# A change to a kernel

A Trainium2 kernel in raw Bass. Each change is traced through the code before it is run; then its result is given, and at the end why.

## The inputs

From the reference program:

~~~python
kernel_name = 'mk_dlrm_tower_d1_rec_r8_547c8e'
~~~

The reference program's inputs, by name, type and shape:

~~~text
r_bottom_output: float32 [512, 128]
ids: int32 [512, 26]
tbl_0: float32 [125000, 128]
tbl_1: float32 [1000, 128]
tbl_2: float32 [1000, 128]
tbl_3: float32 [12500, 128]
tbl_4: float32 [1000, 128]
tbl_5: float32 [12500, 128]
tbl_6: float32 [12500, 128]
tbl_7: float32 [12500, 128]
tbl_8: float32 [1250, 128]
tbl_9: float32 [12500, 128]
tbl_10: float32 [12500, 128]
tbl_11: float32 [12500, 128]
tbl_12: float32 [1250, 128]
tbl_13: float32 [1250, 128]
tbl_14: float32 [12500, 128]
tbl_15: float32 [1250, 128]
tbl_16: float32 [1000, 128]
tbl_17: float32 [1000, 128]
tbl_18: float32 [1000, 128]
tbl_19: float32 [1250, 128]
tbl_20: float32 [1000, 128]
tbl_21: float32 [1000, 128]
tbl_22: float32 [1250, 128]
tbl_23: float32 [1250, 128]
tbl_24: float32 [1000, 128]
tbl_25: float32 [1000, 128]
W_top1: float32 [479, 512]
b_top1: float32 [512]
W_top2: float32 [512, 256]
b_top2: float32 [256]
W_top3: float32 [256, 1]
~~~

## The kernel

This version passes the check below.

~~~python
from contextlib import ExitStack
import concourse.bass as bass
from concourse import mybir
F32 = mybir.dt.float32
F32R = mybir.dt.float32r
I32 = mybir.dt.int32
I16 = mybir.dt.int16
ALU = mybir.AluOpType
ACT = mybir.ActivationFunctionType
B = 512
D = 128
TABLES = 26
NF = TABLES + 1
LANES = 128
TILES = B // LANES
Q = 4
QP = 32
FP = 28
U = LANES // Q
LOOKED_UP = [1, 2, 4, 8, 16, 17, 18, 12, 20, 21, 24, 25]
LONG = [8, 12]
NL = len(LOOKED_UP)
GATHERED = [i for i in range(TABLES) if i not in LOOKED_UP]
NG = len(GATHERED)
SLOTS = [i + 1 for i in GATHERED + LOOKED_UP] + [0]
GROUP = 4
GROUPS = [range(a, min(a + GROUP, NG)) for a in range(0, NG, GROUP)]
TURNS = len(GROUPS)
FIRST_TILES = 3
KP = 128
KCS = (8, 10)
MAX_KC = max(KCS)
MAX_HALF = MAX_KC // 2
DELTAS = NF // 2
ZG = 9
ZC = NF // ZG
ZK = ZG * DELTAS
H1, H2 = 512, 256
M1, M2 = H1 // 128, H2 // 128
UNIT = 16
UNITS = U // UNIT
BANKS = 2
GPS = 2
TOP = 4
LOOK = 4
WARM_UP = 3
WARM_ON = 2
OH_RING = 4
PARTS = 2
PART = B // PARTS
HL_RING = 2
LAST = TILES - 1
RAW_RING = 4
FIRST = 4
FAR_RING = 3
SECOND = (4, 6, 8)
def group(t, g):
    slots = GROUPS[g]
    return range(slots[0], NG + 1) if g == TURNS - 1 and t >= FIRST_TILES else slots
def looked_up(j):
    return FIRST_TILES * LANES if j == 0 else B
def slot_of(j):
    return NG + j
def chunks(j):
    return KCS[1] if LOOKED_UP[j] in LONG else KCS[0]
def work_order():
    order = []
    behind = {2: (0, 0), 3: (0, 1), 5: (0, 2), 6: (0, 3), 7: (1, 0), 8: (1, 1)}
    order += [("compare", 0, 0)]
    for j in range(NL - 2):
        order += [("compare", j + 1, 0), ("look", j, 0)]
        if j in behind:
            order.append(("turn", *behind[j]))
    order.append(("compare", NL - 1, 0))
    order += [("part", NL - 2, 0), ("turn", 1, 2), ("part", NL - 2, 1), ("part", NL - 1, 0), ("turn", 1, 3),
              ("part", NL - 1, 1), ("bottom", 0, 0), ("bottom", 0, 1), ("gram", 0, (0, 12)), ("turn", 2, 0),
              ("part", NL - 2, 2), ("part", NL - 2, 3), ("gram", 0, (12, 32)), ("turn", 2, 1), ("part", NL - 1, 2),
              ("part", NL - 1, 3), ("gram", 1, (0, 12)), ("pairs", 0, 0), ("bottom", 1, 0), ("turn", 2, 2), ("l1", 0, 0),
              ("l1", 0, 1), ("gram", 1, (12, 32)), ("bottom", 1, 1), ("l1", 0, 2), ("l1", 0, 3), ("turn", 2, 3),
              ("l2", 0, 0), ("pairs", 1, 0), ("gram", 2, (0, 12)), ("turn", 3, 0), ("l1", 1, 0), ("bottom", 2, 0),
              ("gram", 2, (12, 16)), ("turn", 3, 1), ("l1", 1, 1), ("l1", 1, 2), ("gram", 2, (16, 32)), ("l1", 1, 3),
              ("l2", 1, 0), ("turn", 3, 2), ("bottom", 2, 1), ("turn", 3, 3), ("pairs", 2, 0), ("gram", 3, (0, 20)),
              ("l1", 2, 0), ("l1", 2, 1), ("l1", 2, 2), ("gram", 3, (20, 32)), ("l1", 2, 3), ("l2", 2, 0),
              ("pairs", 3, 0), ("bottom", 3, 0), ("bottom", 3, 1), ("l1", 3, 0), ("l1", 3, 1), ("l1", 3, 2),
              ("l1", 3, 3), ("l2", 3, 0), ("l2", 3, 1), ("columns", 0, 0), ("l3", 3, 0)]
    return order
ORDER = work_order()
USES = [s for s in ORDER if s[0] in ("turn", "pairs", "l2", "columns", "l3")]
def bank(step, i, part=0):
    return USES.index((step, i, part)) % BANKS
def top_bank(n):
    return GPS + (n + 2) % TOP
def look_bank(j):
    return (j - NL + 2) % LOOK
def spread_bank(j):
    return LOOK + j if j < 2 else look_bank(j)
def part_bank(j, samples):
    return look_bank(j) + 2 * samples
def paired(j):
    return j % 2 == 1
def by_act(j):
    return 2 if j in SECOND else 1
def act_made(j):
    return sum(by_act(i) for i in range(j))
def turn_count(t, g):
    return TURNS * t + g + 1
def tower(nc, bottom, ids, ids_t, ids_16, tables, looked, w1, b1, w2, b2, b2_row, w3, w3_row, out):
    ctx = ExitStack()
    with ctx:
        def sb(name, shape, dt=F32):
            return ctx.enter_context(nc.sbuf_tensor(name, shape, dt))
        def sem(name):
            return ctx.enter_context(nc.semaphore(name))
        with (nc.sbuf_tensor("ids_b", [128, NL - FIRST, B], I16) as ids_b, nc.sbuf_tensor("far", [KP, FAR_RING, B], F32) as far,
              nc.sbuf_tensor("away", [KP, B], F32) as away, nc.sbuf_tensor("idt_h", [NL, B], I16) as idt_h,
              nc.sbuf_tensor("idt_i", [NL, B], I32) as idt_i, nc.sbuf_tensor("idt", [128, B], F32R) as idt,
              nc.sbuf_tensor("pick", [128, FIRST], F32R) as pick):
            pass
        pairs = sb("pairs", [128, 2, NF - 1 + DELTAS, QP])
        zt = sb("zt", [ZK, 2, ZC, LANES])
        h1 = sb("h1", [128, 2, M1, LANES])
        h2 = sb("h2", [128, M2, LANES])
        biased = sb("biased", [128, H2])
        weighted = sb("weighted", [128, H2])
        z = sb("z", [128, NF * DELTAS])
        y = sb("y", [128, LAST])
        y_rows = sb("y_rows", [LAST, LANES])
        y_last = sb("y_last", [1, LANES])
        ids_sb = sb("ids_sb", [128, TILES * TABLES], I32)
        bot = sb("bot", [128, B])
        rows = sb("rows", [128, TILES, NG + 1, D])
        emb = sb("emb", [128, TILES, LANES, FP])
        raw = sb("raw", [KP, RAW_RING, MAX_KC * D])
        hi = sb("hi", [KP, HL_RING, MAX_KC * D], F32R)
        lo = sb("lo", [KP, HL_RING, MAX_KC * D], F32R)
        onehot = sb("onehot", [KP, OH_RING, MAX_HALF, B], F32R)
        row_i = sb("row_i", [KP, 1], I32)
        scrap = sb("scrap", [KP, 1])
        neg_row = sb("neg_row", [KP, 1])
        neg_second = sb("neg_second", [KP, 1])
        ident = sb("ident", [128, 128])
        w1z = sb("w1z", [ZK, ZC, H1])
        w1b = sb("w1b", [128, H1])
        w2_sb = sb("w2_sb", [128, M1, H2])
        w3_sb = sb("w3_sb", [128, M2])
        b1_sb = sb("b1_sb", [128, M1])
        b2_sb = sb("b2_sb", [128, M2])
        w3_rows = sb("w3_rows", [128, H2])
        b2_rows = sb("b2_rows", [128, H2])
        ring = ctx.enter_context(nc.psum_tensor("ring", [128, BANKS, 512], F32))
        acc = ctx.enter_context(nc.psum_tensor("acc", [128, GPS + TOP, 512], F32))
        ids_in = sem("ids_in")
        bot_in = sem("bot_in")
        w1z_in = sem("w1z_in")
        w2_in = sem("w2_in")
        w1b_in = sem("w1b_in")
        first_raw_in = sem("first_raw_in")
        raw_in = [sem(f"raw_in{k}") for k in range(RAW_RING)]
        rows_in = [[sem(f"rows_in{t}_{g}") for g in range(TURNS)] for t in range(TILES)]
        out_done = sem("out_done")
        ident_set = sem("ident_set")
        ones_set = sem("ones_set")
        row_set = sem("row_set")
        row_ready = sem("row_ready")
        second_set = sem("second_set")
        hi_ready = sem("hi_ready")
        lo_ready = sem("lo_ready")
        idb_in = [sem(f"idb_in{k}") for k in range((NL - FIRST) // 2)]
        idt_in = sem("idt_in")
        idt_zero = sem("idt_zero")
        idt_ready = sem("idt_ready")
        idt_stored = sem("idt_stored")
        pick_ready = sem("pick_ready")
        first_ready = sem("first_ready")
        ids_spread = sem("ids_spread")
        far_ready = sem("far_ready")
        away_ready = sem("away_ready")
        oh_dve = sem("oh_dve")
        oh_first = sem("oh_first")
        oh_act = sem("oh_act")
        oh_late = sem("oh_late")
        oh_used = sem("oh_used")
        part_done = sem("part_done")
        emb_part = sem("emb_part")
        turned = sem("turned")
        emb_look = sem("emb_look")
        emb_bot = sem("emb_bot")
        emb_turned = sem("emb_turned")
        gram_done = sem("gram_done")
        pairs_ready = sem("pairs_ready")
        z_ready = sem("z_ready")
        pairs_done = sem("pairs_done")
        zt_ready = sem("zt_ready")
        l1_done = sem("l1_done")
        h1_ready = sem("h1_ready")
        l2_done = sem("l2_done")
        h2_act = sem("h2_act")
        h2_dve = sem("h2_dve")
        h2_biased = sem("h2_biased")
        y_ready = sem("y_ready")
        y_turned = sem("y_turned")
        y_copied = sem("y_copied")
        l3_done = sem("l3_done")
        y_last_ready = sem("y_last_ready")
        block = ctx.enter_context(nc.Block())
        @block.sync
        def _(sp):
            def load_rows(j, c0, c1, landed):
                table = looked[j]
                sp.dma_start(raw[:, j % RAW_RING, c0 * D:c1 * D], table[:, c0 * D:c1 * D]).then_inc(landed, 16)
            def load_ids(k):
                sp.dma_start(ids_b[:, 2 * k:2 * k + 2, :].rearrange("p j b -> p (j b)"),
                             ids_16[FIRST + 2 * k:FIRST + 2 * k + 2, :].rearrange("j b -> (j b)").unsqueeze(0)
                             .broadcast_to([128, 2 * B])).then_inc(idb_in[k], 16)
            sp.dma_start(idt_i[:], ids_t).then_inc(idt_in, 16)
            load_rows(0, 0, chunks(0) // 2, first_raw_in)
            load_rows(0, chunks(0) // 2, chunks(0), raw_in[0])
            load_rows(1, 0, chunks(1), raw_in[1])
            sp.wait_ge(first_raw_in, 16)
            load_rows(2, 0, chunks(2), raw_in[2])
            sp.wait_ge(raw_in[0], 16)
            load_rows(3, 0, chunks(3), raw_in[3])
            sp.wait_ge(idt_stored, 16)
            load_ids(0)
            for j in range(RAW_RING, NL):
                sp.wait_ge(lo_ready, 2 * (j - RAW_RING + 1))
                load_rows(j, 0, chunks(j), raw_in[j % RAW_RING])
                if j % 2 and (j - 3) // 2 < len(idb_in):
                    load_ids((j - 3) // 2)
                if j == NL // 2 - 2:
                    sp.dma_start(bot[:], bottom).then_inc(bot_in, 16)
            sp.wait_ge(oh_used, 2 * (NL - 4))
            sp.dma_start(w1b[:], w1[ZC * ZK:, :]).then_inc(w1b_in, 16)
            sp.dma_start(b1_sb[:], b1).then_inc(w1z_in, 16)
            sp.dma_start(b2_sb[:], b2).then_inc(w2_in, 16)
            sp.dma_start(w3_sb[:], w3).then_inc(w2_in, 16)
            sp.dma_start(b2_rows[:], b2_row.broadcast_to([128, H2])).then_inc(w2_in, 16)
            sp.dma_start(w3_rows[:], w3_row.broadcast_to([128, H2])).then_inc(w2_in, 16)
            sp.dma_start(w1z[:, 0, :], w1[0:ZK, :]).then_inc(w1z_in, 16)
            sp.wait_ge(oh_used, 2 * (NL - 3))
            for c in range(1, ZC):
                sp.dma_start(w1z[:, c, :], w1[c * ZK:(c + 1) * ZK, :]).then_inc(w1z_in, 16)
            sp.wait_ge(oh_used, 2 * (NL - 3) + 1)
            sp.dma_start(w2_sb[:], w2.rearrange("(c k) n -> k c n", c=M1)).then_inc(w2_in, 16)
            sp.wait_ge(y_copied, 1)
            sp.dma_start(out[0:LAST * LANES, :].rearrange("(t p) o -> t (p o)", p=LANES), y_rows[:]).then_inc(out_done, 16)
            sp.wait_ge(y_last_ready, 1)
            sp.dma_start(out[LAST * LANES:, :].rearrange("b o -> o b"), y_last[:]).then_inc(out_done, 16)
            sp.wait_ge(out_done, 16 * 2)
        @block.gpsimd
        def _(pool):
            nc.gpsimd.iota(row_i[:], pattern=[[1, 1]], base=0, channel_multiplier=1).then_inc(row_set, 1)
            pool.wait_ge(ones_set, 1)
            nc.gpsimd.affine_select(out=ident[:], in_=ident[:], compare_op=ALU.is_equal, fill=0.0, base=0,
                                    pattern=[[-1, 128]], channel_multiplier=1).then_inc(ident_set, 1)
            pool.wait_ge(ids_in, 16)
            for t in range(TILES):
                for g in range(TURNS):
                    for slot in group(t, g):
                        table = (GATHERED + LOOKED_UP)[slot]
                        col = t * TABLES + table
                        nc.gpsimd.indirect_dma_start(
                            out=rows[:, t, slot, :], out_offset=None, in_=tables[table],
                            in_offset=bass.IndirectOffsetOnAxis(ap=ids_sb[:, col:col + 1], axis=0),
                        ).then_inc(rows_in[t][g], 16)
        @block.scalar
        def _(act):
            def split(j, half=0):
                if j >= HL_RING:
                    act.wait_ge(oh_used, 2 * (j - HL_RING + 1))
                if j == 0:
                    each = chunks(0) // 2 * D
                    act.wait_ge(raw_in[0] if half else first_raw_in, 16)
                    part = slice(half * each, (half + 1) * each)
                    nc.scalar.copy(hi[:, 0, part], raw[:, 0, part]).then_inc(hi_ready, 1)
                    return
                act.wait_ge(raw_in[j % RAW_RING], 16 * (j // RAW_RING + 1))
                nc.scalar.copy(hi[:, j % HL_RING, 0:chunks(j) * D], raw[:, j % RAW_RING, 0:chunks(j) * D]
                               ).then_inc(hi_ready, 2)
            def difference(j):
                if j < FIRST:
                    act.wait_ge(ids_spread, j + 1)
                    of = acc[0:KP, spread_bank(j), 0:looked_up(j)]
                else:
                    act.wait_ge(idb_in[(j - FIRST) // 2], 16)
                    of = ids_b[0:KP, j - FIRST, :]
                if j >= FAR_RING:
                    act.wait_ge(oh_dve, 2 * (j - FAR_RING + 1))
                nc.scalar.activation(far[:, j % FAR_RING, 0:looked_up(j)], of, ACT.Abs,
                                     bias=neg_row[:]).then_inc(far_ready, 1)
            act.dma_start(ids_sb[:], ids).then_inc(ids_in, 16)
            act.wait_ge(row_ready, 1)
            act.wait_ge(second_set, 1)
            nc.scalar.activation(scrap[:], neg_row[:], ACT.Abs)
            for step, t, part in ORDER:
                if step == "compare":
                    if t == 0:
                        difference(0)
                        act.wait_ge(idt_ready, 1)
                        act.dma_start(ids_16, idt_h[:]).then_inc(idt_stored, 16)
                        split(0, 0)
                    n = 2 * t
                    act.wait_ge(far_ready, t + 1)
                    if n >= OH_RING:
                        act.wait_ge(oh_used, n - OH_RING + 1)
                    nc.scalar.activation(onehot[:, n % OH_RING, 0, 0:looked_up(t)], far[:, t % FAR_RING, 0:looked_up(t)],
                                         ACT.Relu, bias=1.0, scale=-1.0).then_inc(oh_act, 1)
                    if t == 0:
                        split(0, 1)
                        difference(1)
                    if 0 < t < HL_RING:
                        split(t)
                    if by_act(t) > 1:
                        if SECOND.index(t):
                            act.wait_ge(oh_act, act_made(t))
                        nc.scalar.activation(away[:], far[:, t % FAR_RING, :], ACT.Abs,
                                             bias=neg_second[:]).then_inc(away_ready, 1)
                        act.wait_ge(away_ready, SECOND.index(t) + 1)
                        nc.scalar.activation(onehot[:, n % OH_RING, 1, :], away[:], ACT.Relu,
                                             bias=1.0, scale=-1.0).then_inc(oh_act, 1)
                    if 0 < t < NL - 1:
                        difference(t + 1)
                elif step == "look":
                    if t + HL_RING < NL:
                        split(t + HL_RING)
                    if paired(t):
                        first, b = slot_of(t - 1), look_bank(t - 1)
                        act.wait_ge(oh_used, 2 * (t + 1))
                        tiles = FIRST_TILES if t == 1 else TILES
                        nc.scalar.copy(emb[:, 0:tiles, :, first:first + 2],
                                       acc[:, b:b + 2, 0:tiles * LANES].rearrange("d j (t p) -> d t p j", t=tiles)
                                       ).then_inc(emb_look, 1 if t == 1 else 2)
                        if t == 1:
                            nc.scalar.copy(emb[:, tiles:, :, first + 1],
                                           acc[:, b + 1, tiles * LANES:].rearrange("d (t p) -> d t p", p=LANES)
                                           ).then_inc(emb_look, 1)
                    if t == NL // 2:
                        act.wait_ge(bot_in, 16)
                        nc.scalar.copy(emb[:, :, :, NF - 1].rearrange("d t (u q) -> d t q u", q=Q),
                                       bot[:].rearrange("d (t q u) -> d t q u", t=TILES, q=Q)).then_inc(emb_bot, 1)
                elif step == "part":
                    samples, half = divmod(part, 2)
                    if (t, part) == (NL - 2, 1):
                        act.wait_ge(part_done, 1)
                        nc.scalar.copy(emb[:, 0:TILES // PARTS, :, slot_of(t)],
                                       acc[:, part_bank(t, 0), 0:PART].rearrange("d (t p) -> d t p", p=LANES)
                                       ).then_inc(emb_part, 1)
                    if (t, half) == (NL - 1, 1):
                        if samples == 0:
                            act.wait_ge(part_done, 2)
                            for i in range(TILES // PARTS):
                                nc.scalar.copy(emb[:, i, :, slot_of(t)],
                                               acc[:, part_bank(t, 0), i * LANES:(i + 1) * LANES]).then_inc(emb_part, 1)
                            continue
                        first, b = slot_of(NL - 2), part_bank(NL - 2, samples)
                        act.wait_ge(part_done, samples + 2)
                        nc.scalar.copy(emb[:, samples * TILES // PARTS:(samples + 1) * TILES // PARTS, :, first:first + 2],
                                       acc[:, b:b + 2, 0:PART].rearrange("d j (t p) -> d t p j", p=LANES)
                                       ).then_inc(emb_part, 1)
                elif step == "turn":
                    act.wait_ge(turned, turn_count(t, part))
                    b = bank(step, t, part)
                    slots = group(t, part)
                    n = len(slots)
                    nc.scalar.copy(emb[:, t, :, slots[0]:slots[0] + n],
                                   ring[:, b, 0:n * LANES].rearrange("d (p f) -> d p f", f=n)
                                   ).then_inc(emb_turned, 1)
                elif step == "pairs":
                    if t >= 2:
                        act.wait_ge(l1_done, 2 * (t - 1))
                    act.wait_ge(pairs_done, t + 1)
                    b = bank(step, t)
                    nc.scalar.copy(zt[:, t % 2, :, :], ring[0:ZK, b, 0:ZC * LANES].rearrange("k (c p) -> k c p", c=ZC)
                                   ).then_inc(zt_ready, 1)
                elif step == "l1":
                    if t == 0:
                        act.wait_ge(w1z_in, 16 * (ZC + 1))
                    if t >= 2:
                        act.wait_ge(l2_done, t - 1)
                    half, m = divmod(part, M1 // 2)
                    if m == 0:
                        continue
                    act.wait_ge(l1_done, 2 * t + half + 1)
                    for n in range(M1 // 2):
                        m = M1 // 2 * half + n
                        nc.scalar.activation(h1[:, t % 2, m, :], acc[:, top_bank(2 * t + half), n * LANES:(n + 1) * LANES],
                                             ACT.Relu, bias=b1_sb[:, m:m + 1]).then_inc(h1_ready, 1)
                elif step == "l2" and (t, part) == (LAST, 0):
                    b = bank(step, t, part)
                    act.wait_ge(w2_in, 16 * 5)
                    act.wait_ge(l2_done, LAST + 1)
                    nc.scalar.activation(h2[:, 0, :], ring[:, b, 0:LANES], ACT.Relu,
                                         bias=b2_sb[:, 0:1]).then_inc(h2_act, 1)
                elif step == "columns":
                    act.wait_ge(y_turned, 1)
                    nc.scalar.copy(y_rows[:], ring[0:LAST, bank(step, t), 0:LANES]).then_inc(y_copied, 1)
                elif step == "l3":
                    act.wait_ge(l3_done, 1)
                    nc.scalar.copy(y_last[:], ring[0:1, bank(step, t), 0:LANES]).then_inc(y_last_ready, 1)
        @block.vector
        def _(dve):
            nc.vector.memset(ident[:], 1.0).then_inc(ones_set, 1)
            nc.vector.memset(idt[:].bitcast(F32), 0.0).then_inc(idt_zero, 1)
            nc.vector.memset(neg_second[:], -float(KP)).then_inc(second_set, 1)
            dve.wait_ge(row_set, 1)
            nc.vector.tensor_scalar(neg_row[:], row_i[:], -1.0, None, ALU.mult).then_inc(row_ready, 1)
            dve.wait_ge(ident_set, 1)
            nc.vector.tensor_copy(pick[:], ident[:, 0:FIRST]).then_inc(pick_ready, 1)
            dve.wait_ge(idt_in, 16)
            dve.wait_ge(idt_zero, 1)
            nc.vector.tensor_copy(idt[0:NL, :], idt_i[:]).then_inc(first_ready, 1)
            nc.vector.tensor_copy(idt_h[:], idt_i[:]).then_inc(idt_ready, 1)
            def rest(t, half):
                start, end = half * chunks(t) // 2 * D, (half + 1) * chunks(t) // 2 * D
                dve.wait_ge(hi_ready, 2 * t + half + 1)
                if t >= HL_RING:
                    dve.wait_ge(oh_used, 2 * (t - HL_RING + 1))
                nc.vector.tensor_tensor(lo[:, t % HL_RING, start:end], raw[:, t % RAW_RING, start:end],
                                        hi[:, t % HL_RING, start:end].bitcast(F32),
                                        ALU.subtract).then_inc(lo_ready, 1)
            for step, t, part in ORDER:
                if step == "compare":
                    dve.wait_ge(far_ready, t + 1)
                    for half in range(2):
                        n = 2 * t + half
                        if n >= OH_RING:
                            dve.wait_ge(oh_used, n - OH_RING + 1)
                        for k in range(by_act(t) if half == 0 else 0, chunks(t) // 2):
                            c = half * chunks(t) // 2 + k
                            of = slice(0, looked_up(t) if t < NL - 2 else PART)
                            ins = nc.vector.tensor_scalar(onehot[:, n % OH_RING, k, of], far[:, t % FAR_RING, of], float(KP * c),
                                                          None, ALU.is_equal)
                            if n == 0 and k < chunks(t) // 2 - 1:
                                ins.then_inc(oh_first, 1)
                        ins.then_inc(oh_dve, 1)
                        rest(t, half)
                    if t == NL - 1:
                        for n in range(2 * (NL - 2), 2 * NL):
                            j, half = divmod(n, 2)
                            for k in range(by_act(j) if half == 0 else 0, chunks(j) // 2):
                                c = half * chunks(j) // 2 + k
                                ins = nc.vector.tensor_scalar(onehot[:, n % OH_RING, k, PART:], far[:, j % FAR_RING, PART:],
                                                              float(KP * c), None, ALU.is_equal)
                            ins.then_inc(oh_late, 1)
                elif step == "gram":
                    if part[1] != U:
                        continue
                    if t >= 2:
                        dve.wait_ge(z_ready, t - 1)
                    dve.wait_ge(gram_done, UNITS * (t + 1))
                    grams = acc[:, 0:UNITS, 0:UNIT * NF].rearrange("p n (u g) -> p g n u", g=NF)
                    nc.vector.transpose(pairs[:, t % 2, 0:NF - 1, :].rearrange("p g (n u) -> p g n u", n=UNITS),
                                        grams[:, 1:NF]).then_inc(pairs_ready, 1)
                    nc.vector.transpose(pairs[:, t % 2, NF - 1:, :].rearrange("p g (n u) -> p g n u", n=UNITS),
                                        grams[:, 0:DELTAS]).then_inc(pairs_ready, 1)
                    dve.wait_ge(pairs_ready, 2 * (t + 1))
                    if t:
                        dve.wait_ge(pairs_done, t)
                    start = pairs[:, t % 2, 0, 0:1]
                    picked = bass.AP(start.tensor, start.offset, [list(start.ap[0]), [QP + 1, NF], [QP, DELTAS]])
                    nc.vector.tensor_copy(z[:].rearrange("p (g e) -> p g e", g=NF), picked).then_inc(z_ready, 1)
                elif step == "l2" and t < LAST:
                    if t == 0:
                        dve.wait_ge(w2_in, 16 * 5)
                    if t:
                        dve.wait_ge(y_ready, t)
                    dve.wait_ge(l2_done, t + 1)
                    nc.vector.tensor_tensor(biased[:], ring[:, bank(step, t), 0:H2], b2_rows[:],
                                            ALU.add).then_inc(h2_biased, 1)
                    dve.wait_ge(h2_biased, t + 1)
                    nc.vector.scalar_tensor_tensor(weighted[:], biased[:], 0.0, w3_rows[:], ALU.max, ALU.mult,
                                                   accum_out=y[:, t:t + 1]).then_inc(y_ready, 1)
                elif step == "l2" and part == 1:
                    dve.wait_ge(l2_done, LAST + 2)
                    nc.vector.tensor_scalar(h2[:, 1, :], ring[:, bank(step, t, 1), 0:LANES],
                                            b2_sb[:, 1:2], 0.0, ALU.add, ALU.max).then_inc(h2_dve, 1)
        @block.tensor
        def _(pe):
            def wait_emptied(step, t, part=0):
                n = USES.index((step, t, part))
                if n < BANKS:
                    return
                was, i, g = USES[n - BANKS]
                if was == "turn":
                    pe.wait_ge(emb_turned, turn_count(i, g))
                elif was == "pairs":
                    pe.wait_ge(zt_ready, i + 1)
                elif was == "l2" and i < LAST:
                    pe.wait_ge(h2_biased, i + 1)
                elif was == "l2":
                    pe.wait_ge(h2_dve if g else h2_act, 1)
                elif was == "columns":
                    pe.wait_ge(y_copied, 1)
            def warm(count):
                for n in range(count):
                    nc.tensor.matmul(acc[:, look_bank(0), 0:LANES], ident[:], ident[:], start=True, stop=True)
            pe.wait_ge(ident_set, 1)
            warm(WARM_UP)
            for step, t, part in ORDER:
                b = bank(step, t, part) if step in ("turn", "pairs", "l2", "columns", "l3") else None
                if step == "compare":
                    if t > 0:
                        continue
                    pe.wait_ge(pick_ready, 1)
                    pe.wait_ge(first_ready, 1)
                    for n in range(FIRST):
                        nc.tensor.matmul(acc[:, spread_bank(n), 0:looked_up(n)], pick[:, n:n + 1].broadcast_to([128, 128]),
                                         idt[:, 0:looked_up(n)], start=True, stop=True).then_inc(ids_spread, 1)
                    warm(WARM_ON)
                elif step == "look":
                    if t >= LOOK:
                        pe.wait_ge(emb_look, (t - LOOK) // 2 * 2 + 2)
                    for half in range(2):
                        n = 2 * t + half
                        if n > 0:
                            pe.wait_ge(oh_dve, n + 1)
                        pe.wait_ge(hi_ready, n + 1)
                        for part_of in (hi, lo):
                            if part_of is lo:
                                pe.wait_ge(lo_ready, n + 1)
                            each = chunks(t) // 2
                            for i in range(each):
                                k = (i + by_act(t)) % each if half == 0 else i
                                if n == 0 and part_of is hi and k >= by_act(t):
                                    if k < each - 1:
                                        pe.wait_ge(oh_first, k - by_act(t) + 1)
                                    else:
                                        pe.wait_ge(oh_dve, 1)
                                c = each * half + k
                                if part_of is hi and c < by_act(t):
                                    pe.wait_ge(oh_act, act_made(t) + c + 1)
                                mm = nc.tensor.matmul(acc[:, look_bank(t), 0:looked_up(t)], part_of[:, t % HL_RING, c * D:(c + 1) * D],
                                                      onehot[:, n % OH_RING, k, 0:looked_up(t)],
                                                      start=(half == 0 and i == 0 and part_of is hi),
                                                      stop=(half == 1 and i == each - 1 and part_of is lo))
                        mm.then_inc(oh_used, 1)
                elif step == "part":
                    samples, half = divmod(part, 2)
                    b = part_bank(t, samples)
                    if half == 0:
                        pe.wait_ge(emb_look, NL - 4 + 2 * samples)
                    n = 2 * t + half
                    if samples == 0:
                        pe.wait_ge(oh_dve, n + 1)
                        pe.wait_ge(hi_ready, n + 1)
                    else:
                        pe.wait_ge(oh_late, n - 2 * (NL - 2) + 1)
                    each = chunks(t) // 2
                    for part_of in (hi, lo):
                        if samples == 0 and part_of is lo:
                            pe.wait_ge(lo_ready, n + 1)
                        for i in range(each):
                            k = (i + by_act(t)) % each if half == 0 else i
                            c = each * half + k
                            if samples == 0 and part_of is hi and c < by_act(t):
                                pe.wait_ge(oh_act, act_made(t) + c + 1)
                            mm = nc.tensor.matmul(acc[:, b, 0:PART], part_of[:, t % HL_RING, c * D:(c + 1) * D],
                                                  onehot[:, n % OH_RING, k, samples * PART:(samples + 1) * PART],
                                                  start=(half == 0 and i == 0 and part_of is hi),
                                                  stop=(half == 1 and i == each - 1 and part_of is lo))
                    if (t, half) == (NL - 1, 1) or (t, part) == (NL - 2, 1):
                        mm.then_inc(part_done, 1)
                elif step == "turn":
                    wait_emptied(step, t, part)
                    slots = group(t, part)
                    pe.wait_ge(rows_in[t][part], 16 * len(slots))
                    turn = ring[:, b, 0:len(slots) * LANES].rearrange("d (p f) -> d p f", f=len(slots))
                    for n, slot in enumerate(slots):
                        mm = nc.tensor.transpose(turn[:, :, n], rows[:, t, slot, :],
                                                 ident[:])
                    mm.then_inc(turned, 1)
                elif step == "gram":
                    start, end = part
                    if start == 0:
                        if t == 0:
                            pe.wait_ge(emb_bot, 1)
                        else:
                            pe.wait_ge(pairs_ready, 2 * t)
                        pe.wait_ge(emb_part, t + 2 if t < TILES // PARTS else 4)
                        pe.wait_ge(emb_turned, turn_count(t, TURNS - 1))
                    for k in range(start, end):
                        unit, at = divmod(k, UNIT)
                        if t == 0 and k == UNIT:
                            pe.wait_ge(emb_part, 3)
                        for q in range(Q):
                            one = emb[:, t, Q * k + q, 0:NF]
                            mm = nc.tensor.matmul(acc[QP * q:QP * q + NF, unit, at * NF:(at + 1) * NF],
                                                  one, one, start=True, stop=True)
                        if at == UNIT - 1:
                            mm.then_inc(gram_done, 1)
                elif step == "pairs":
                    wait_emptied(step, t)
                    pe.wait_ge(z_ready, t + 1)
                    for c in range(ZC):
                        mm = nc.tensor.transpose(ring[0:ZK, b, c * LANES:(c + 1) * LANES],
                                                 z[:, c * ZK:(c + 1) * ZK], ident[:])
                    mm.then_inc(pairs_done, 1)
                elif step == "bottom":
                    n = 2 * t + part
                    if n == 0:
                        pe.wait_ge(w1b_in, 16)
                    if n == 2:
                        pe.wait_ge(emb_part, 4)
                    if n >= TOP:
                        pe.wait_ge(h1_ready, M1 // 2 * (n - TOP + 1))
                    for m in range(M1 // 2):
                        c = M1 // 2 * part + m
                        nc.tensor.matmul(acc[:, top_bank(n), m * LANES:(m + 1) * LANES], w1b[:, c * 128:(c + 1) * 128],
                                         bot[:, t * LANES:(t + 1) * LANES], start=(m == 0), stop=False)
                elif step == "l1":
                    half, m = divmod(part, M1 // 2)
                    if part == 0:
                        pe.wait_ge(zt_ready, t + 1)
                    if t == 0 and part == 0:
                        pe.wait_ge(w1z_in, 16 * (ZC + 1))
                    for c in range(ZC):
                        mm = nc.tensor.matmul(acc[:, top_bank(2 * t + half), m * LANES:(m + 1) * LANES],
                                              w1z[:, c, part * 128:(part + 1) * 128], zt[:, t % 2, c, :],
                                              start=False, stop=(m == M1 // 2 - 1 and c == ZC - 1))
                    if part % 2:
                        mm.then_inc(l1_done, 1)
                elif step == "l2" and t < LAST:
                    wait_emptied(step, t)
                    if t == 0:
                        pe.wait_ge(w2_in, 16 * 5)
                    for k in range(M1):
                        pe.wait_ge(h1_ready, M1 * t + k + 1)
                        mm = nc.tensor.matmul(ring[:, b, 0:H2], h1[:, t % 2, k, :], w2_sb[:, k, :], start=(k == 0),
                                              stop=(k == M1 - 1))
                    mm.then_inc(l2_done, 1)
                elif step == "l2":
                    if part == 0:
                        wait_emptied(step, t, 0)
                        wait_emptied(step, t, 1)
                        turns = [(0, 0), (1, 0), (0, 1), (1, 1), (2, 0), (3, 0)]
                    else:
                        turns = [(2, 1), (3, 1)]
                    for k, m in turns:
                        if m == 0:
                            pe.wait_ge(h1_ready, M1 * t + k + 1)
                        mm = nc.tensor.matmul(ring[:, bank(step, t, m), 0:LANES], w2_sb[:, k, m * 128:(m + 1) * 128],
                                              h1[:, t % 2, k, :], start=(k == 0), stop=(k == M1 - 1))
                    mm.then_inc(l2_done, 1)
                elif step == "columns":
                    wait_emptied(step, t)
                    pe.wait_ge(y_ready, LAST)
                    nc.tensor.transpose(ring[0:LAST, b, 0:LANES], y[:], ident[:]).then_inc(y_turned, 1)
                elif step == "l3":
                    wait_emptied(step, t)
                    for k in range(M2):
                        pe.wait_ge(h2_dve if k else h2_act, 1)
                        mm = nc.tensor.matmul(ring[0:1, b, 0:LANES], w3_sb[:, k:k + 1], h2[:, k, :],
                                              start=(k == 0), stop=(k == M2 - 1))
                    mm.then_inc(l3_done, 1)
def pair_rows():
    rows = []
    for g in range(NF):
        for delta in range(1, DELTAS + 1):
            i, j = sorted((SLOTS[g], SLOTS[(g + delta) % NF]))
            rows.append(i * (2 * NF - i - 1) // 2 + j - i - 1)
    return rows
def kernel(**inputs):
    import numpy as np
    import concourse.bacc as bacc
    from concourse.bass_utils import run_bass_kernel_spmd
    nc = bacc.Bacc("TRN2", target_bir_lowering=False, num_devices=1)
    arrays = {}
    def given(name, array):
        array = np.ascontiguousarray(array)
        arrays[name] = array
        return nc.dram_tensor(name, array.shape, mybir.dt.from_np(array.dtype), kind="ExternalInput").ap()
    w1 = np.asarray(inputs["W_top1"])
    order = pair_rows() + list(range(NF * DELTAS, w1.shape[0]))
    ids = np.asarray(inputs["ids"]).reshape(TILES, Q, U, TABLES).transpose(0, 2, 1, 3).reshape(TILES, LANES, TABLES)
    bottom_d = given("bottom_t", np.asarray(inputs["r_bottom_output"]).T)
    ids_d = given("ids", ids.transpose(1, 0, 2).reshape(LANES, TILES * TABLES))
    ids_t_d = given("ids_t", ids.reshape(B, TABLES).T[LOOKED_UP])
    ids_16_d = nc.dram_tensor("ids_16", (NL, B), I16, kind="Internal").ap()
    tables_d = {i: given(f"tbl_{i}", inputs[f"tbl_{i}"]) for i in GATHERED + LOOKED_UP[:1]}
    looked_d = []
    for j, i in enumerate(LOOKED_UP):
        table = np.asarray(inputs[f"tbl_{i}"])
        table = table[np.minimum(np.arange(KP * chunks(j)), table.shape[0] - 1)]
        looked_d.append(given(f"looked_{i}", table.reshape(chunks(j), KP, D).transpose(1, 0, 2).reshape(KP, -1)))
    w1_d = given("w1", w1[order])
    b1_d = given("b1", np.asarray(inputs["b_top1"]).reshape(M1, 128).T)
    w2_d = given("w2", inputs["W_top2"])
    b2_d = given("b2", np.asarray(inputs["b_top2"]).reshape(M2, 128).T)
    b2_row_d = given("b2_row", np.asarray(inputs["b_top2"]).reshape(1, H2))
    w3_row_d = given("w3_row", np.asarray(inputs["W_top3"]).reshape(1, H2))
    w3_d = given("w3", np.asarray(inputs["W_top3"]).reshape(M2, 128).T)
    out_d = nc.dram_tensor("out", (B, 1), F32, kind="ExternalOutput").ap()
    tower(nc, bottom_d, ids_d, ids_t_d, ids_16_d, tables_d, looked_d, w1_d, b1_d, w2_d, b2_d, b2_row_d, w3_d, w3_row_d, out_d)
    return run_bass_kernel_spmd(nc, [arrays], core_ids=[0]).results[0]["out"]
~~~

## The check

Each version is built for the chip and then run in the instruction-level simulator with its race detector on. The run must end, and the outputs must be finite and agree with the reference within bounds. A version can fail by a data race, a semaphore race, a deadlock, NaN or inf, wrong values, a read of memory that it has not written, or a refusal by the build. The simulator fills memory that was never written with NaN and refuses most reads of bytes that still belong to an earlier tile.

## Change 1, to the kernel above

~~~diff
--- before.py
+++ after.py
@@ -288,6 +288,13 @@
                     act.wait_ge(oh_dve, 2 * (j - FAR_RING + 1))
                 nc.scalar.activation(far[:, j % FAR_RING, 0:looked_up(j)], of, ACT.Abs,
                                      bias=neg_row[:]).then_inc(far_ready, 1)
+            def first_chunk(j):
+                n = 2 * j
+                act.wait_ge(far_ready, j + 1)
+                if n >= OH_RING:
+                    act.wait_ge(oh_used, n - OH_RING + 1)
+                nc.scalar.activation(onehot[:, n % OH_RING, 0, 0:looked_up(j)], far[:, j % FAR_RING, 0:looked_up(j)],
+                                     ACT.Relu, bias=1.0, scale=-1.0).then_inc(oh_act, 1)
             act.dma_start(ids_sb[:], ids).then_inc(ids_in, 16)
             act.wait_ge(row_ready, 1)
             act.wait_ge(second_set, 1)
@@ -299,12 +306,8 @@
                         act.wait_ge(idt_ready, 1)
                         act.dma_start(ids_16, idt_h[:]).then_inc(idt_stored, 16)
                         split(0, 0)
-                    n = 2 * t
-                    act.wait_ge(far_ready, t + 1)
-                    if n >= OH_RING:
-                        act.wait_ge(oh_used, n - OH_RING + 1)
-                    nc.scalar.activation(onehot[:, n % OH_RING, 0, 0:looked_up(t)], far[:, t % FAR_RING, 0:looked_up(t)],
-                                         ACT.Relu, bias=1.0, scale=-1.0).then_inc(oh_act, 1)
+                    if t < NL - 1:
+                        first_chunk(t)
                     if t == 0:
                         split(0, 1)
                         difference(1)
@@ -320,6 +323,8 @@
                                              bias=1.0, scale=-1.0).then_inc(oh_act, 1)
                     if 0 < t < NL - 1:
                         difference(t + 1)
+                    if t == NL - 2:
+                        first_chunk(NL - 1)
                 elif step == "look":
                     if t + HL_RING < NL:
                         split(t + HL_RING)
~~~

### Trace

**Step 1. The hunks.**
- Hunk 1 adds the ScalarE helper `first_chunk(j)`. It waits on `far_ready` and, for n >= 4, on `oh_used`. It reads `far[:, j % 3]`, writes `onehot[:, 2j % 4, 0]` and increments `oh_act`.
- Hunk 2 replaces the inline body in the `compare` step with `if t < NL - 1: first_chunk(t)`, so t = 11 is skipped there.
- Hunk 3 calls `first_chunk(11)` at the end of `compare` 10, after `difference(11)`.

No shape, buffer, bank or semaphore is new.

**Step 2. Is the helper the same code for t = 0..10?** The removed lines are `n = 2 * t`, `act.wait_ge(far_ready, t + 1)`, the conditional `oh_used` wait, and the activation with `oh_act` +1. The helper repeats each with j.
- t = 0: `far_ready` 1, no `oh_used` wait, slot 0, width 384.
- t = 5: `far_ready` 6, n = 10, `oh_used` 7, slot 2, width 512.
- t = 10: `far_ready` 11, n = 20, `oh_used` 17, slot 0.

Is the local `n` needed later in the step? The `by_act(t) > 1` branch uses `n % OH_RING`, and the assignment `n = 2 * t` in the outer body is gone. The diff context must be read exactly: the minus lines include `n = 2 * t`, and the branch below still holds `nc.scalar.activation(onehot[:, n % OH_RING, 1, :], away[:], ...)`. This needs a step of its own.

**Step 3. What is `n` in the `by_act(t) > 1` branch now?** The helper's `n` is local to `first_chunk`. In the ScalarE function the name `n` is also assigned elsewhere:
- `n = len(slots)` in the `turn` step;
- `for n in range(M1 // 2)` in the `l1` step.

So in the function's own scope `n` is a local variable whose last assignment comes from those places. `SECOND = (4, 6, 8)`, so the branch first runs at `compare` 4.

The order of the front is compare 0, compare 1, look 0, compare 2, look 1, compare 3, look 2, turn (0,0), compare 4, look 3, turn (0,1), compare 5, look 4, compare 6, look 5, turn (0,2), compare 7, look 6, turn (0,3), compare 8.

`turn` (0,0) runs before `compare` 4, since `behind = {2: (0, 0), ...}`. It sets `n = len(group(0, 0))`. NG = 26 - 12 = 14, so GROUPS has lengths 4, 4, 4, 2 and n = 4. No NameError arises, and Python traces on with a stale value.

**Step 4. Slots written by the second-chunk activation.**
- t = 4: intended n = 8, slot 0. Stale n = 4 gives 4 % 4 = 0, the right slot.
- t = 6: intended n = 12, slot 0. The last turn is (0,1), n = 4, slot 0, right.
- t = 8: intended n = 16, slot 0. The last turn is (0,3), whose group is `GROUPS[3]` = range(12, 14). `group` extends it only when `t >= FIRST_TILES`, and here t = 0, so n = 2 and the slot is 2 % 4 = 2.

At t = 8 the activation therefore writes `onehot[:, 2, 1, :]` instead of `onehot[:, 0, 1, :]`.

**Step 5. Who else uses slot 2, chunk 1 at that point?** Slot 2 belongs to n = 14 (table 7, half 0), then n = 18 (table 9, half 0).

ScalarE at `compare` 8 has waited for `oh_used >= 16 - 4 + 1 = 13`, which covers n = 12 only. The matmuls of n = 14 are released by `oh_used` 15, and no wait asks for it before the `away` activations. `oh_act >= act_made(8)` is 8 + 2 = 10, which is ScalarE's own count. `away_ready >= 3` is ScalarE's own as well.

For n = 14, table 7 has 8 chunks, each = 4, and `by_act(7)` = 1. VectorE writes k = 1..3 of slot 2, chunk 1 included: `for k in range(by_act(t) if half == 0 else 0, ...)`. TensorE reads `onehot[:, 14 % 4, k, ...]` in `look` 7, which follows `compare` 8 in the order. Is there a line that puts ScalarE's stray write after those reads? None is printed. `oh_used` 13 is met at the end of `look` 6 half 0, before `look` 7 begins.

**Step 6. Is VectorE's write ordered against the stray write?** VectorE writes slot 2 chunk 1 for n = 14 in its `compare` 7, after `oh_used >= 11`, and signals `oh_dve` 15. ScalarE's waits before the stray write include `oh_dve` in `difference(8)`, where 2 * (8 - 3 + 1) = 12. That covers n up to 11, not n = 14. The writes are unordered, and so are the stray write and TensorE's reads in `look` 7. Both pairs overlap on all 128 partitions.

**Step 7. The value side.** `onehot[:, 0, 1, :]` for n = 16 is not written by VectorE, whose k starts at `by_act(8)` = 2. TensorE at `look` 8 half 0 reads k = 1 of slot 0, which still holds n = 12's chunk 1, the one-hot of table 6. Table 8's chunk 1 contribution is wrong. Slot 2 chunk 1 in `look` 7 may also hold table 8's one-hot. Both would give finite wrong sums, behind the race.

**Step 8. The move itself, `first_chunk(11)`.** It waits `far_ready` 12, posted by `difference(11)` just above, and `oh_used` 19. `look` 9 half 0 on TensorE needs `emb_look` 6 (looks 1, 3, 5), `hi_ready` 19 (from `split(9)` in look 7), `lo_ready` 19 and `oh_act` 13, all of them issued earlier on ScalarE. There is no cycle. Slot 22 % 4 = 2 chunk 0 was last read by n = 18, which `oh_used` 19 covers. The `oh_act` total stays 15, and TensorE's waits of 14 and 15 keep their order. The move is sound.

**Step 9. Weighing.** The relocation closes on its `oh_used` 19 wait. The fault is the lost outer `n`: at `compare` 8 the second-chunk write lands in slot 2 while n = 14 is still being filled and read there. The missing order does not depend on timing, so a race detector should report it during the run, before outputs can be compared. Wrong values are the second forecast, since stale slot 0 data reaches `look` 8 on every schedule.

Verdict before the run: it fails with a data race (chance of passing: 3 in 100).

### Result

The version failed with a data race.

~~~text
RaceCondition: Single-core race (core 0)
WRITE(onehot) without proper synchronization with prior op READ(onehot) which is PE instruction #145, but this WRITE is only synchronized with PE instructions through #139.
Prior Instruction I-974 :  PE Matmult wait:S[lo_ready]>=15 out=[dt.float32@acc_set+512:[[3072, 128], [1, 512]]] in=[dt.float32r@onehot_set+5632:[[10240, 128], [1, 512]], dt.float32r@lo_set+1408:[[2560, 128], [1, 128]]] start_tensor_calc=False stop_tensor_calc=False tile_size=(128, 128) tile_position=(0, 0) 
Current Instruction I-388 : ACT Activation wait:S[away_ready]>=3 out=[dt.float32r@onehot_set+5632:[[10240, 128], [1, 512]]] in=[dt.float32@away_set:[[512, 128], [1, 512]], 1, -1, 0] func=ActivationFunctionType.Relu  update:S[oh_act]++1
~~~

## Trying a fix

Steps 3 to 5 found this. ACT's `away_ready` 3 write is table 8's; offset 5632 is slot 2, chunk 1, which PE #145, behind `lo_ready` 15, reads for n = 14. Synchronization through #139 stops short. The second-chunk activation must index by 2 * t itself.

~~~diff
--- before.py
+++ after.py
@@ -320,5 +320,5 @@
                                              bias=neg_second[:]).then_inc(away_ready, 1)
                         act.wait_ge(away_ready, SECOND.index(t) + 1)
-                        nc.scalar.activation(onehot[:, n % OH_RING, 1, :], away[:], ACT.Relu,
+                        nc.scalar.activation(onehot[:, 2 * t % OH_RING, 1, :], away[:], ACT.Relu,
                                              bias=1.0, scale=-1.0).then_inc(oh_act, 1)
                     if 0 < t < NL - 1:
~~~

Tables 4, 6 and 8 now all write slot 0, and `first_chunk(t)` has already waited for the readers of that slot's previous contents. The moved `first_chunk(11)` waits for `oh_used` 19, which look 9 can post from work ScalarE issued earlier, and `oh_act` still totals 15 in table order. No other ScalarE line uses the lost `n`. The remaining risk is a fault in the early write that the first race hid. Chance of passing: 95 in 100.

The patched version passed the check.

The run confirms the cure: the race is gone, and neither the early `first_chunk(NL - 1)` nor the count of 15 brought another fault. The patched version was not run on a chip. The patch adds no wait and gives up no part of the change; the code shows no other place to mend. In the forecast, "from work ScalarE issued earlier" is false as a full account: look 9 also needs VectorE's `lo_ready` 19 and `oh_dve` 19.

## Why change 1 failed

The deciding rule is Python's: a plain assignment inside a helper, as in `first_chunk`, makes a local name and does not set the caller's variable. Before the change, the step's own `n = 2 * t` gave both ScalarE writes one slot, whose earlier readers the `oh_used` wait covered.

A chip would be harmed too (not run): its engines meet only at semaphores, and table 8's chunk 1 keeps table 6's one-hot on every schedule.

The trace in hindsight. Steps 3 to 5 decided it: the lost outer `n`, its value 2 at `compare` 8, and a write into slot 2 that `look` 7 still reads.

Step 5 is false in "table 7 has 8 chunks, each = 4" and "k = 1..3": `LOOKED_UP[7]` is 12, which is in `LONG`, so it has 10 chunks, 5 per half, and VectorE writes k = 1..4. Chunk 1 is in both ranges.

Step 5 also passed over stronger orders, `oh_used` 14 in `split(8)` and `turned` 4; neither reaches look 7. Step 8 is false in "all of them issued earlier on ScalarE": `lo_ready` 19 comes from VectorE's `rest(9, 0)` in `compare` 9, and look 9 half 0 also waits for VectorE's `oh_dve` 19. Neither needs the moved call, so there is still no cycle.

The failing run settles the PE read against the ACT write. It stopped before it could show the VectorE pair of step 6 or the wrong values of step 7; the patched version has neither. The patched version keeps the early `first_chunk(NL - 1)`, as step 8 found sound.

To carry over. When inline code moves into a helper, list each local it assigned and search the rest of the caller for reads of it. A same-named variable set in another branch can hide the loss and redirect a ring slot.
